# Placement and number of the PSUM banks for the setup transposes in the Mamba and binary-conv kernel

A Trainium2 kernel in raw Bass, reviewed for correctness before it was run.

## The reference

~~~python
import numpy as np
import jax
import jax.numpy as jnp
def _softmax(x, axis=-1):
    return jax.nn.softmax(x, axis=axis)
def _gelu(x):
    return jax.nn.gelu(x, approximate=True)
def _silu(x):
    return jax.nn.silu(x)
def _sigmoid(x):
    return jax.nn.sigmoid(x)
def _layernorm(x, axis=-1, eps=1e-05):
    m = jnp.mean(x, axis=axis, keepdims=True)
    v = jnp.var(x, axis=axis, keepdims=True)
    return (x - m) / jnp.sqrt(v + eps)
def _scatter_add(tgt, idx, src, axis=0):
    return tgt.at[idx].add(src)
def _segment_sum(src, seg, n):
    return jax.ops.segment_sum(src, seg, n)
kernel_name = 'mk_conv_seq_d2_conv_nchw256_r2_7018dc'
def setup_inputs(seed: int=0):
    np.random.seed(seed)
    _w = jnp.asarray
    def _rec_inputs():
        import jax
        import jax.numpy as jnp
        _gk = jax.random.key(seed)
        x = -0.0002928 + 1 * jax.random.normal(jax.random.fold_in(_gk, 1), (4, 128, 32, 32), jnp.float32)
        return x
    x = _rec_inputs()
    def _L0_conv_setup():
        import jax, jax.numpy as jnp
        import numpy as np
        D_MODEL = 128
        EXPAND = 2
        D_STATE = 16
        D_CONV = 4
        D_INNER = EXPAND * D_MODEL
        DT_RANK = (D_MODEL + 15) // 16
        def _mamba_params(key):
            ks = jax.random.split(key, 5)
            def rn(k, shape, scale):
                return jax.random.normal(k, shape, jnp.float32) * scale
            return dict(W_in=rn(ks[0], (2 * D_INNER, D_MODEL), D_MODEL ** (-0.5)), conv_w=rn(ks[1], (D_INNER, D_CONV), D_CONV ** (-0.5)), conv_b=jnp.zeros((D_INNER,), jnp.float32), W_x=rn(ks[2], (DT_RANK + 2 * D_STATE, D_INNER), D_INNER ** (-0.5)), W_dt=rn(ks[3], (D_INNER, DT_RANK), DT_RANK ** (-0.5)), b_dt=jnp.full((D_INNER,), -4.0, jnp.float32), A_log=jnp.log(jnp.broadcast_to(jnp.arange(1, D_STATE + 1, dtype=jnp.float32), (D_INNER, D_STATE))), D_skip=jnp.ones((D_INNER,), jnp.float32), W_out=rn(ks[4], (D_MODEL, D_INNER), D_INNER ** (-0.5)))
        def _mamba(x, W_in, conv_w, conv_b, W_x, W_dt, b_dt, A_log, D_skip, W_out):
            B, L, _ = x.shape
            xz = jnp.einsum('bld,ed->ble', x, W_in)
            xc, z = jnp.split(xz, 2, axis=-1)
            xt = jnp.transpose(xc, (0, 2, 1))
            xt = jax.lax.conv_general_dilated(xt, conv_w[:, None, :], (1,), [(D_CONV - 1, 0)], feature_group_count=D_INNER)
            xc = jax.nn.silu(jnp.transpose(xt, (0, 2, 1)) + conv_b)
            dbc = jnp.einsum('ble,re->blr', xc, W_x)
            dt = jax.nn.softplus(jnp.einsum('blr,er->ble', dbc[..., :DT_RANK], W_dt) + b_dt)
            Bm = dbc[..., DT_RANK:DT_RANK + D_STATE]
            Cm = dbc[..., DT_RANK + D_STATE:]
            A = -jnp.exp(A_log)
            def step(h, inp):
                dt_t, B_t, C_t, x_t = inp
                dA = jnp.exp(dt_t[:, :, None] * A)
                h = dA * h + (dt_t * x_t)[:, :, None] * B_t[:, None, :]
                return (h, jnp.einsum('bdn,bn->bd', h, C_t))
            h0 = jnp.zeros((B, D_INNER, D_STATE), x.dtype)
            xs = (jnp.transpose(dt, (1, 0, 2)), jnp.transpose(Bm, (1, 0, 2)), jnp.transpose(Cm, (1, 0, 2)), jnp.transpose(xc, (1, 0, 2)))
            _, ys = jax.lax.scan(step, h0, xs)
            y = jnp.transpose(ys, (1, 0, 2)) + xc * D_skip
            y = y * jax.nn.silu(z)
            return jnp.einsum('ble,de->bld', y, W_out)
        key = jax.random.key(seed)
        kx, k1, k2 = jax.random.split(key, 3)
        x = jax.random.normal(kx, (4, D_MODEL, 32, 32), jnp.float32)
        p1 = {k + '1': v for k, v in _mamba_params(k1).items()}
        p2 = {k + '2': v for k, v in _mamba_params(k2).items()}
        return {'x': x, **p1, **p2}
    _L0_conv_all = _L0_conv_setup()
    _L0_conv_in = {k: v for k, v in _L0_conv_all.items() if k in ('W_in1', 'conv_w1', 'conv_b1', 'W_x1', 'W_dt1', 'b_dt1', 'A_log1', 'D_skip1', 'W_out1', 'W_in2', 'conv_w2', 'conv_b2', 'W_x2', 'W_dt2', 'b_dt2', 'A_log2', 'D_skip2', 'W_out2')}
    del _L0_conv_all
    def _L1_conv_setup():
        import jax, jax.numpy as jnp
        import numpy as np
        EPS = 1e-05
        def batch_norm(x, gamma, beta):
            mean = jnp.mean(x, axis=(0, 2, 3), keepdims=True)
            var = jnp.mean((x - mean) ** 2, axis=(0, 2, 3), keepdims=True)
            xhat = (x - mean) * jax.lax.rsqrt(var + EPS)
            return xhat * gamma[None, :, None, None] + beta[None, :, None, None]
        def quantize_w1bit(w):
            E = jax.lax.stop_gradient(jnp.mean(jnp.abs(w)))
            wq = E * jnp.sign(w)
            return w + jax.lax.stop_gradient(wq - w)
        def conv3x3(x, w):
            return jax.lax.conv_general_dilated(x, w, window_strides=(1, 1), padding=((1, 1), (1, 1)), dimension_numbers=('NCHW', 'OIHW', 'NCHW'))
        key = jax.random.key(seed)
        ks = jax.random.split(key, 3)
        B, Cin, Cout, H, W = (32, 128, 128, 56, 56)
        return {'x': jax.random.normal(ks[0], (B, Cin, H, W), jnp.float32), 'gamma0': jnp.ones((Cin,), jnp.float32), 'beta0': jnp.zeros((Cin,), jnp.float32), 'w0': jax.random.normal(ks[1], (Cout, Cin, 3, 3), jnp.float32) * 0.05, 'gamma1': jnp.ones((Cout,), jnp.float32), 'beta1': jnp.zeros((Cout,), jnp.float32), 'w1': jax.random.normal(ks[2], (Cout, Cout, 3, 3), jnp.float32) * 0.05}
    _L1_conv_all = _L1_conv_setup()
    _L1_conv_in = {k: v for k, v in _L1_conv_all.items() if k in ('gamma0', 'beta0', 'w0', 'gamma1', 'beta1', 'w1')}
    del _L1_conv_all
    return {'x': x, 'L0_conv_W_in1': _L0_conv_in['W_in1'], 'L0_conv_conv_w1': _L0_conv_in['conv_w1'], 'L0_conv_conv_b1': _L0_conv_in['conv_b1'], 'L0_conv_W_x1': _L0_conv_in['W_x1'], 'L0_conv_W_dt1': _L0_conv_in['W_dt1'], 'L0_conv_b_dt1': _L0_conv_in['b_dt1'], 'L0_conv_A_log1': _L0_conv_in['A_log1'], 'L0_conv_D_skip1': _L0_conv_in['D_skip1'], 'L0_conv_W_out1': _L0_conv_in['W_out1'], 'L0_conv_W_in2': _L0_conv_in['W_in2'], 'L0_conv_conv_w2': _L0_conv_in['conv_w2'], 'L0_conv_conv_b2': _L0_conv_in['conv_b2'], 'L0_conv_W_x2': _L0_conv_in['W_x2'], 'L0_conv_W_dt2': _L0_conv_in['W_dt2'], 'L0_conv_b_dt2': _L0_conv_in['b_dt2'], 'L0_conv_A_log2': _L0_conv_in['A_log2'], 'L0_conv_D_skip2': _L0_conv_in['D_skip2'], 'L0_conv_W_out2': _L0_conv_in['W_out2'], 'L1_conv_gamma0': _L1_conv_in['gamma0'], 'L1_conv_beta0': _L1_conv_in['beta0'], 'L1_conv_w0': _L1_conv_in['w0'], 'L1_conv_gamma1': _L1_conv_in['gamma1'], 'L1_conv_beta1': _L1_conv_in['beta1'], 'L1_conv_w1': _L1_conv_in['w1']}
def reference(x, L0_conv_W_in1, L0_conv_conv_w1, L0_conv_conv_b1, L0_conv_W_x1, L0_conv_W_dt1, L0_conv_b_dt1, L0_conv_A_log1, L0_conv_D_skip1, L0_conv_W_out1, L0_conv_W_in2, L0_conv_conv_w2, L0_conv_conv_b2, L0_conv_W_x2, L0_conv_W_dt2, L0_conv_b_dt2, L0_conv_A_log2, L0_conv_D_skip2, L0_conv_W_out2, L1_conv_gamma0, L1_conv_beta0, L1_conv_w0, L1_conv_gamma1, L1_conv_beta1, L1_conv_w1):
    import jax
    import jax.numpy as jnp
    def _L0_conv_ref(x, W_in1, conv_w1, conv_b1, W_x1, W_dt1, b_dt1, A_log1, D_skip1, W_out1, W_in2, conv_w2, conv_b2, W_x2, W_dt2, b_dt2, A_log2, D_skip2, W_out2):
        import jax, jax.numpy as jnp
        import numpy as np
        D_MODEL = 128
        EXPAND = 2
        D_STATE = 16
        D_CONV = 4
        D_INNER = EXPAND * D_MODEL
        DT_RANK = (D_MODEL + 15) // 16
        def _mamba_params(key):
            ks = jax.random.split(key, 5)
            def rn(k, shape, scale):
                return jax.random.normal(k, shape, jnp.float32) * scale
            return dict(W_in=rn(ks[0], (2 * D_INNER, D_MODEL), D_MODEL ** (-0.5)), conv_w=rn(ks[1], (D_INNER, D_CONV), D_CONV ** (-0.5)), conv_b=jnp.zeros((D_INNER,), jnp.float32), W_x=rn(ks[2], (DT_RANK + 2 * D_STATE, D_INNER), D_INNER ** (-0.5)), W_dt=rn(ks[3], (D_INNER, DT_RANK), DT_RANK ** (-0.5)), b_dt=jnp.full((D_INNER,), -4.0, jnp.float32), A_log=jnp.log(jnp.broadcast_to(jnp.arange(1, D_STATE + 1, dtype=jnp.float32), (D_INNER, D_STATE))), D_skip=jnp.ones((D_INNER,), jnp.float32), W_out=rn(ks[4], (D_MODEL, D_INNER), D_INNER ** (-0.5)))
        def _mamba(x, W_in, conv_w, conv_b, W_x, W_dt, b_dt, A_log, D_skip, W_out):
            B, L, _ = x.shape
            xz = jnp.einsum('bld,ed->ble', x, W_in)
            xc, z = jnp.split(xz, 2, axis=-1)
            xt = jnp.transpose(xc, (0, 2, 1))
            xt = jax.lax.conv_general_dilated(xt, conv_w[:, None, :], (1,), [(D_CONV - 1, 0)], feature_group_count=D_INNER)
            xc = jax.nn.silu(jnp.transpose(xt, (0, 2, 1)) + conv_b)
            dbc = jnp.einsum('ble,re->blr', xc, W_x)
            dt = jax.nn.softplus(jnp.einsum('blr,er->ble', dbc[..., :DT_RANK], W_dt) + b_dt)
            Bm = dbc[..., DT_RANK:DT_RANK + D_STATE]
            Cm = dbc[..., DT_RANK + D_STATE:]
            A = -jnp.exp(A_log)
            def step(h, inp):
                dt_t, B_t, C_t, x_t = inp
                dA = jnp.exp(dt_t[:, :, None] * A)
                h = dA * h + (dt_t * x_t)[:, :, None] * B_t[:, None, :]
                return (h, jnp.einsum('bdn,bn->bd', h, C_t))
            h0 = jnp.zeros((B, D_INNER, D_STATE), x.dtype)
            xs = (jnp.transpose(dt, (1, 0, 2)), jnp.transpose(Bm, (1, 0, 2)), jnp.transpose(Cm, (1, 0, 2)), jnp.transpose(xc, (1, 0, 2)))
            _, ys = jax.lax.scan(step, h0, xs)
            y = jnp.transpose(ys, (1, 0, 2)) + xc * D_skip
            y = y * jax.nn.silu(z)
            return jnp.einsum('ble,de->bld', y, W_out)
        b, c, h, w = x.shape
        x1 = x.reshape(b * h, w, c)
        x2 = x.reshape(b * w, h, c)
        y1 = _mamba(x1, W_in1, conv_w1, conv_b1, W_x1, W_dt1, b_dt1, A_log1, D_skip1, W_out1).reshape(b, c, h, w)
        y2 = _mamba(x2, W_in2, conv_w2, conv_b2, W_x2, W_dt2, b_dt2, A_log2, D_skip2, W_out2).reshape(b, c, h, w)
        return y1 + y2 + x
    def _L1_conv_ref(x, gamma0, beta0, w0, gamma1, beta1, w1):
        import jax, jax.numpy as jnp
        import numpy as np
        EPS = 1e-05
        def batch_norm(x, gamma, beta):
            mean = jnp.mean(x, axis=(0, 2, 3), keepdims=True)
            var = jnp.mean((x - mean) ** 2, axis=(0, 2, 3), keepdims=True)
            xhat = (x - mean) * jax.lax.rsqrt(var + EPS)
            return xhat * gamma[None, :, None, None] + beta[None, :, None, None]
        def quantize_w1bit(w):
            E = jax.lax.stop_gradient(jnp.mean(jnp.abs(w)))
            wq = E * jnp.sign(w)
            return w + jax.lax.stop_gradient(wq - w)
        def conv3x3(x, w):
            return jax.lax.conv_general_dilated(x, w, window_strides=(1, 1), padding=((1, 1), (1, 1)), dimension_numbers=('NCHW', 'OIHW', 'NCHW'))
        out = jax.nn.relu(batch_norm(x, gamma0, beta0))
        shortcut = x
        out = conv3x3(out, quantize_w1bit(w0))
        out = jax.nn.relu(batch_norm(out, gamma1, beta1))
        out = conv3x3(out, quantize_w1bit(w1))
        return out + shortcut
    def _gn(v, G=32, eps=1e-05):
        B_, C_, H_, W_ = v.shape
        g = v.reshape(B_, G, C_ // G, H_, W_)
        m = jnp.mean(g, axis=(2, 3, 4), keepdims=True)
        s = jnp.var(g, axis=(2, 3, 4), keepdims=True)
        return ((g - m) / jnp.sqrt(s + eps)).reshape(v.shape)
    def _ln_c(v, eps=1e-06):
        m = jnp.mean(v, axis=1, keepdims=True)
        s = jnp.var(v, axis=1, keepdims=True)
        return (v - m) / jnp.sqrt(s + eps)
    def _ln_t(v, eps=1e-05):
        m = jnp.mean(v, axis=-1, keepdims=True)
        s = jnp.var(v, axis=-1, keepdims=True)
        return (v - m) / jnp.sqrt(s + eps)
    def _to_tokens(v):
        B_, C_, H_, W_ = v.shape
        return v.reshape(B_, C_, H_ * W_).transpose(0, 2, 1)
    def _from_tokens(t, like):
        B_, C_, H_, W_ = like.shape
        return t.transpose(0, 2, 1).reshape(B_, C_, H_, W_)
    x = _L0_conv_ref(x, L0_conv_W_in1, L0_conv_conv_w1, L0_conv_conv_b1, L0_conv_W_x1, L0_conv_W_dt1, L0_conv_b_dt1, L0_conv_A_log1, L0_conv_D_skip1, L0_conv_W_out1, L0_conv_W_in2, L0_conv_conv_w2, L0_conv_conv_b2, L0_conv_W_x2, L0_conv_W_dt2, L0_conv_b_dt2, L0_conv_A_log2, L0_conv_D_skip2, L0_conv_W_out2)
    x = _L1_conv_ref(x, L1_conv_gamma0, L1_conv_beta0, L1_conv_w0, L1_conv_gamma1, L1_conv_beta1, L1_conv_w1)
    return x
_drawn_inputs = setup_inputs
def setup_inputs(seed=0):
    import zlib
    import numpy as np
    out = dict(_drawn_inputs(seed))
    spreads = {'L0_conv_conv_b1': (0.0, 0.1),
     'L0_conv_b_dt1': (-4.0, 0.6),
     'L0_conv_D_skip1': (1.0, 0.2),
     'L0_conv_conv_b2': (0.0, 0.1),
     'L0_conv_b_dt2': (-4.0, 0.6),
     'L0_conv_D_skip2': (1.0, 0.2),
     'L1_conv_gamma0': (1.0, 0.2),
     'L1_conv_beta0': (0.0, 0.1),
     'L1_conv_gamma1': (1.0, 0.2),
     'L1_conv_beta1': (0.0, 0.1)}
    factors = {'L0_conv_A_log1': 3.239}
    for name, (base, spread) in spreads.items():
        noise = np.random.default_rng([zlib.crc32(name.encode()), seed]).standard_normal(out[name].shape)
        drawn = base * np.exp(spread * noise) if base else spread * noise
        out[name] = jnp.asarray(drawn.astype(out[name].dtype))
    for name, factor in factors.items():
        out[name] = (out[name] * factor).astype(out[name].dtype)
    return out
~~~

## The kernel before

This version failed with a data race:

~~~text
PsumBankConflict: PSUM bank conflict (core 0): DVE READ(bank) and the earlier PE WRITE(bank) both use PSUM bank 3, partitions 0-31, and nothing orders them: the earlier instruction is PE instruction #102 and engine DVE is only synchronized with PE instructions through #92. Two engines may not access one 2048-byte PSUM bank within the same 32-partition quadrant at the same time, reads included and whether or not their bytes overlap (here partitions 0-127 on PE and 0-127 on DVE): the bank is one single-ported RAM per partition and the hardware does not arbitrate. On trn2 the NEFF runs to completion and NRT reports TRAINIUM_NC_ERROR_TYPE_PSUM_COLLISION (NRT_EXEC_COMPLETED_WITH_ERR, code 1004), a colliding read can return corrupted data and a colliding Activation or DVE write is mostly dropped; measured for every pairing of a PE write, an Activation read or write and a DVE read or write in one block, clean across quadrants and across banks. Order the two with a semaphore wait, or put them on different banks. (neuron-cc's scheduler fences such pairs, in a pass concourse does not run; Tile serializes the accesses to each PSUM bank.)
Prior Instruction I-6001 :  PE Matmult out=[dt.float32@bank_set+1920:[[4096, 128], [1, 128]]] in=[dt.float32@ident_set:[[128, 128], [1, 128]], dt.float32@product0_set+896:[[1024, 128], [1, 128]]] start_tensor_calc=True stop_tensor_calc=True is_transpose=True tile_size=(128, 128) tile_position=(0, 0)  update:S[turned_input]++1
[cut]
~~~

Parts that the change does not touch are left out, as marked.

~~~python
from contextlib import ExitStack
import concourse.bass as bass
from concourse import mybir
ALU = mybir.AluOpType
ACT = mybir.ActivationFunctionType
AX = mybir.AxisListType
F32 = mybir.dt.float32
BF16 = mybir.dt.bfloat16
F32R = mybir.dt.float32r
NB, C, H, W = 4, 128, 32, 32
HW = H * W
D = C
L = W
E_IN = 2 * D
HALVES = E_IN // 128
NST = 16
RANK = D // 16
VECTORS = 3
KCONV = 4
TOKENS = NB * HW
CHUNK = 512
CSEQ = CHUNK // L
BLOCKS = CHUNK // 128
MAMBAS = 2
CHUNKS_PER_IMAGE = HW // CHUNK
ITEMS_PER_IMAGE = CHUNKS_PER_IMAGE * MAMBAS
ITEMS = NB * ITEMS_PER_IMAGE
LAST = ITEMS * NST
BC = 2 * NST
PARTS = 2
LPAD = KCONV - 1
TAPS = 9
EPS = 1e-5
TILES = NB * 2
ROWS = H // 2
PADDED = W + 1
PART = NB * H * PADDED + 2
WCOUNT = C * C * TAPS
SLOTS = 9
PAIRS = 2
PRODUCTS = 3
FAR = 1e33
A_LEAST = 1e-30
TURNED = (1, 3, 6, 7, 10, 13, 14, 15)
PLAIN = tuple(s for s in range(NST) if s not in TURNED)
POOL_C = (0, 1, 2, 3, 7, 8, 10, 12, 14, 15)
DVE_C = tuple(s for s in range(NST) if s not in POOL_C)
B_GROUPS = ((0,), (2,), (4, 5), (8, 9), (11, 12))
C_GROUPS = tuple((s, s + 1) for s in range(0, NST, 2))
PE_TAPS = {13: ((2, 0),), 14: ((2, 1),), 1: ((1, 2), (1, 3)), 3: ((1, 4), (1, 5), (1, 6), (1, 7))}
PE_OUT = {8: (0,), 10: (1, 2), 11: (3,)}
PE_TURNS = {1: (3,), 4: (6,), 5: (7,), 8: (10,), 11: (13,), 12: (14,), 13: (15,), 15: (17,)}
PE_SUMS = {0: (-4, -3), 2: (-2,), 3: (-1,), 4: (0,), 6: (1, 2), 8: (3, 4), 9: (5,), 10: (6, 7), 11: (8,), 12: (9,),
           13: (10,), 15: (11,)}
POOL_B = {0: (4,), 1: (5,), 5: (8, 9), 8: (11, 12), 12: (16,), 13: (18,)}
ACT_DECAYS = {1: (2,), 3: (4,), 4: (5,), 7: (8,), 8: (9,), 9: (11,), 10: (12,), 15: (16,)}
ACT_TURNED = {2: (3, 6), 4: (7,), 8: (10,), 9: (13,), 13: (14,), 14: (15, 17)}
ACT_EARLY = {6: (13,), 13: (15,), 15: (17,)}
ACT_PRODUCTS = {3: (7,), 4: (10,), 12: (14,), 15: (19, 22)}
PE_Z = 4
PE_DBC = 6
PE_DT = 7
PE_B_TOK = 9
PE_U_TOK = (11, 12)
ACT_XC = 4
ACT_GATE = 6
ACT_DBC = 7
ACT_DT = 8
ACT_B_TOK = 12
ACT_U_TOK = (13, 14)
POOL_U = 8
LATE_SUMS = sum(e < 0 for states in PE_SUMS.values() for e in states)
DVE_POST = 4
DVE_OUT = 13
POST_INSIDE = True
AT_KERNELS = (8, 9, 10)
AT_STATS = 8
AT_EXACT = (11, 12)
AT_EARLY_OUT = (5, 6, 8, 9)
AT_EARLY_ADD = (7, 10)
# ... lines 81 to 88 left out
def mamba_conv_kernel(nc, t, out):
    x = t["x"]
    ctx = ExitStack()
    with ctx:
        def sb(name, shape, dt=F32):
            return ctx.enter_context(nc.sbuf_tensor(name, shape, dt))
        def sem(name):
            return ctx.enter_context(nc.semaphore(name))
# ... lines 97 to 106 left out
        XROWS = BC + RANK
# ... lines 108 to 115 left out
        RAW_SLOT = raw_free[0] // (HALVES * CHUNK)
# ... lines 117 to 143 left out
        X_IMAGE = (HW // L) * (LPAD + L)
        res = [x_flat[:, b * X_IMAGE:b * X_IMAGE + HW] for b in range(NB)]
        xc = [sb(f"xc{m}", [128, HALVES, CHUNK]) for m in range(2)]
        gate = [sb(f"gate{m}", [128, HALVES, CHUNK]) for m in range(2)]
        dt = [sb(f"dt{m}", [128, HALVES, CHUNK]) for m in range(2)]
        u = sb("u", [128, HALVES, CHUNK])
        u_tok = sb("u_tok", [128, BLOCKS, E_IN])
        b_tok = [sb(f"b_tok{m}", [128, BLOCKS, NST]) for m in range(2)]
        product = [sb(f"product{j}", [128, BLOCKS, E_IN]) for j in range(PRODUCTS)]
        dbc = sb("dbc", [XROWS, CHUNK])
        wide = sb("wide", [128, len(PLAIN) + NST, CHUNK])
        b_wide, c_wide = wide[:, 0:len(PLAIN), :], wide[:, len(PLAIN):, :]
        room = wide[:, :, :].rearrange("p s n -> p (s n)")
        k_exact = [room[:, n * TAPS * 128:(n + 1) * TAPS * 128].bitcast(F32R).rearrange("p (q e) -> p q e", e=128)
                   for n in range(2)]
        PARTS_AT = 2 * TAPS * 128
        parts = [room[:, PARTS_AT + p * PART:PARTS_AT + (p + 1) * PART] for p in range(PARTS)]
        COVERED = -(-(PARTS_AT + PARTS * PART) // CHUNK) - len(PLAIN)
        act_f = u_tok[:, :, :].rearrange("p (a b) d -> p a (b d)", a=2)
        bc_rows = [nc.dram_tensor(f"bc_rows{j}", [BC, CHUNK], F32, kind="Internal").ap() for j in range(2)]
        stats = sb("stats", [128, TILES, 6])
        mv = sb("mv", [128, 2])
        bn_tmp = sb("bn_tmp", [128, 4])
        bn_ab = sb("bn_ab", [128, 4])
        bn_a = [bn_ab[:, n:n + 1] for n in range(2)]
        bn_b = [bn_ab[:, 2 + n:3 + n] for n in range(2)]
        banks = ctx.enter_context(nc.psum_tensor("bank", [128, 8, CHUNK], F32))
        bank = [banks[:, i, :] for i in range(8)]
        pair = [banks[:, HALVES * j:HALVES * j + HALVES, :] for j in range(PAIRS)]
        y_sum = banks[:, 4:6, :]
        work = [bank[6], bank[7]]
        load_taps = [sem(f"load_taps{m}") for m in range(2)]
        load_small = [sem(f"load_small{m}") for m in range(2)]
        load_a = [sem(f"load_a{m}") for m in range(2)]
        load_out = [sem(f"load_out{m}") for m in range(2)]
        load_x = [sem(f"load_x{q}") for q in range(3)]
        load_res = [sem(f"load_res{b}") for b in range(NB)]
        load_k = sem("load_k")
        consts = sem("consts")
        zeros = sem("zeros")
        identities = sem("identities")
        twin_ready = sem("twin_ready")
        a_exp = sem("a_exp")
        a_ready = sem("a_ready")
        taps_ready = sem("taps_ready")
        k_signed = sem("k_signed")
        k_mm = sem("k_mm")
        k_copied = sem("k_copied")
        k_summed = sem("k_summed")
        k_mean_ready = sem("k_mean_ready")
        setup_mm = sem("setup_mm")
        setup_act = sem("setup_act")
        setup_dve = sem("setup_dve")
        taps_mm = sem("taps_mm")
        z_mm = sem("z_mm")
        dbc_mm = sem("dbc_mm")
        b_tok_mm = sem("b_tok_mm")
        dt_mm = sem("dt_mm")
        u_tok_mm = sem("u_tok_mm")
        xc_ready = sem("xc_ready")
        gate_ready = sem("gate_ready")
        dbc_ready = sem("dbc_ready")
        b_tok_ready = sem("b_tok_ready")
        dt_ready = sem("dt_ready")
        u_ready = sem("u_ready")
        dt_far = sem("dt_far")
        u_tok_ready = sem("u_tok_ready")
        product_ready = sem("product_ready")
        turned_input = sem("turned_input")
        turned_decay = sem("turned_decay")
        rows_stored = sem("rows_stored")
        b_loaded = [sem(f"b_loaded{q}") for q in range(len(B_GROUPS))]
        c_loaded = [sem(f"c_loaded{q}") for q in range(len(C_GROUPS))]
        plain_decay = sem("plain_decay")
        plain_input = sem("plain_input")
        scanned = sem("scanned")
        output_dve = sem("output_dve")
        output_pool = sem("output_pool")
        summed = sem("summed")
        diag_ready = sem("diag_ready")
        gated = sem("gated")
        out_mm = sem("out_mm")
        res_added = sem("res_added")
        stat_done = sem("stat_done")
        bn_mv = sem("bn_mv")
        bn_std = sem("bn_std")
        bn_step = sem("bn_step")
        bn_ready = sem("bn_ready")
        k_exact_ready = sem("k_exact_ready")
        pads_ready = sem("pads_ready")
        act_hi = sem("act_hi")
        act_full = sem("act_full")
        act_lo = sem("act_lo")
        conv_mm = sem("conv_mm")
        y_ready = sem("y_ready")
        y_stored = sem("y_stored")
        block = ctx.enter_context(nc.Block())
        def wait(eng, semaphore, count):
            if count > 0:
                eng.wait_ge(semaphore, count)
        def wait_output(eng, n):
            if by_pool(n):
                wait(eng, output_pool, pool_outputs(n + 1))
            else:
                wait(eng, output_dve, dve_outputs(n + 1))
        def wait_pair_free(eng, n):
            last = n - PAIRS
            if last < 0:
                return
            if by_pool(last):
                wait(eng, scanned, last + 1)
            else:
                wait(eng, output_dve, dve_outputs(last + 1))
        def wait_slot_free(eng, n):
            wait(eng, summed, n - SLOTS + 1)
            if RAW_SLOT <= n < SLOTS:
                eng.wait_ge(setup_mm, WEIGHT_GROUPS)
        def image_output(k):
            half = k % ITEMS_PER_IMAGE
            return half if k >= ITEMS_PER_IMAGE and half < 2 else None
        def outputs_before(k):
            return 2 * (k // ITEMS_PER_IMAGE - 1) + k % ITEMS_PER_IMAGE
        def padded(part):
            return parts[part][:, 1:1 + NB * H * PADDED].rearrange("p (r w) -> p r w", w=PADDED)
        def inner(part, n):
            return padded(part)[:, n * ROWS:(n + 1) * ROWS, 0:W]
        def by_row(tokens):
            return tokens.rearrange("p (r w) -> p r w", w=W)
        def tile(n):
            return state[:, n % SLOTS, :, :]
        def flat(halves):
            return halves.rearrange("p h n -> p (h n)")
        def over_halves(row):
            return row.unsqueeze(1).to_broadcast([128, HALVES, CHUNK])
        def res_half(n):
            return res[n // 2][:, n % 2 * CHUNK:(n % 2 + 1) * CHUNK]
        X_PIECES = ((0, 1), (1, 2), (2, TOKENS // CHUNK))
        def load_x_tokens(eng, piece):
            rows = x.rearrange("b c h w -> (b c h w)").rearrange("(a p d) -> p a d", p=128, d=D)
            a, b = (4 * q for q in X_PIECES[piece])
            eng.dma_start(x_tok[:, a:b, :], rows[:, a:b, :]).then_inc(load_x[piece], 16)
        def load_w_in(eng, m):
            eng.dma_start(w_in_raw[m][:, :, :],
                          t[f"L0_conv_W_in{m + 1}"].rearrange("(a p) d -> p a d", p=128)).then_inc(load_taps[m], 16)
        def load_conv_w(eng, m):
            eng.dma_start(conv_w[m][:, :, :],
                          t[f"L0_conv_conv_w{m + 1}"].rearrange("(a p) k -> p a k", p=128)).then_inc(load_taps[m], 16)
        def load_w_x(eng, m):
            w = t[f"L0_conv_W_x{m + 1}"]
            eng.dma_start(w_x_raw[m][0:BC, :], w[RANK:RANK + BC, :]).then_inc(load_small[m], 16)
            eng.dma_start(w_x_raw[m][BC:XROWS, :], w[0:RANK, :]).then_inc(load_small[m], 16)
        def load_vectors(eng, m):
            for v, name in enumerate(("conv_b", "b_dt", "D_skip")):
                eng.dma_start(vectors_raw[m][HALVES * v:HALVES * v + HALVES, :],
                              t[f"L0_conv_{name}{m + 1}"].rearrange("(a p) -> a p", p=128)).then_inc(load_small[m], 16)
        def load_w_dt(eng, m):
            eng.wait_ge(zeros, m + 1)
            eng.dma_start(w_dt_raw[m][:, :, BC:],
                          t[f"L0_conv_W_dt{m + 1}"].rearrange("(a p) r -> p a r", p=128)).then_inc(load_small[m], 16)
        def load_a_log(eng, m):
            eng.dma_start(a_neg[m][:, :, :],
                          t[f"L0_conv_A_log{m + 1}"].rearrange("(a p) n -> p a n", p=128)).then_inc(load_a[m], 16)
        def load_w_out(eng, m):
            rows = t[f"L0_conv_W_out{m + 1}"].rearrange("c (h i q) -> c i h q", h=HALVES, i=2)
            for i in range(2):
                eng.dma_start(w_out_raw[m][:, 128 * i:128 * i + 128].rearrange("c (h q) -> c h q", h=HALVES),
                              rows[:, i, :, :]).then_inc(load_out[m], 16)
        TAP_LOADS = 16 * 2
        SMALL_LOADS = 16 * (2 + VECTORS + 1)
        OUT_LOADS = 16 * 2
        K_LOADS = 16 * 2 * 3
        def tap_groups(m):
            return [("tap", m, [w_tap_raw[m][:, h, k, :] for k in range(KCONV)], 128, (0, 128),
                     w_tap[m][:, h, :, :].rearrange("p k e -> p (k e)")) for h in range(HALVES)]
        def z_group(m):
            return ("z", m, [w_in_raw[m][:, HALVES + h, :] for h in range(HALVES)], 128, (0, 128),
                    w_z[m][:, :, :].rearrange("p i (h q) -> p h i q", h=HALVES))
        def small_groups(m):
            return [("small", m, [vectors_raw[m]], VECTORS * HALVES, (0, 128), vectors[m][:, :]),
                    ("small", m, [w_x_raw[m][:, 128 * h:128 * h + 128] for h in range(HALVES)], XROWS, (0, 128),
                     w_x[m][:, :, :].rearrange("p a e -> p (a e)")),
                    ("small", m, [w_dt_raw[m][:, h, :] for h in range(HALVES)], 128, (BC, XROWS), w_dt[m][BC:, :])]
        def out_group(m):
            return ("out", m, [w_out_raw[m][:, 128 * h:128 * h + 128] for h in range(HALVES)], 128, (0, 128),
                    w_out[m][:, :, :].rearrange("p a e -> p (a e)"))
        def x_group(g):
            return ("x", g, [x_tok[:, 4 * g + a, :] for a in range(4)], 128, (0, 128),
                    x_t[:, g * CSEQ:(g + 1) * CSEQ, LPAD:])
        GROUPS = [x_group(0), *tap_groups(0), z_group(0), *small_groups(0), out_group(0),
                  *tap_groups(1), z_group(1), *small_groups(1), out_group(1), *(x_group(g) for g in range(1, TOKENS // CHUNK))]
        NG = len(GROUPS)
        BY_ACT = (0, 2, 9, 11, 13)
        GROUPS_FIRST, GROUPS_AT_TAPS, GROUPS_AT_DBC, GROUPS_AT_DT = range(0, 5), range(5, 7), range(7, 8), range(8, 14)
        GROUPS_AT_B_TOK, GROUPS_AT_U_TOK = range(14, 16), range(16, NG)
        WEIGHT_GROUPS = NG - (TOKENS // CHUNK - 1)
        def copied(g):
            mine = [q for q in range(g + 1) if (q in BY_ACT) == (g in BY_ACT)]
            return (setup_act if g in BY_ACT else setup_dve), len(mine)
        X_PIECE = [0, 1] + [2] * (TOKENS // CHUNK - 2)
        QUARTERS = [(0, 0), (1, 1), (0, 1), (1, 0)]
        SETUP_BANKS = 3
        def z_place(k):
            return bank[0:HALVES] if k == 0 else work
        def setup_bank(g):
            return bank[3 + g % SETUP_BANKS]
        def setup_copy(eng, copy, g, done):
            what, _, sources, cols, (lo, hi), target = GROUPS[g]
            src = setup_bank(g)[lo:hi, 0:cols * len(sources)]
            if what == "x":
                src = src.rearrange("p (q l) -> p q l", l=L)
            if what == "z":
                src = src.rearrange("p (h i q) -> p h i q", h=HALVES, i=2)
            eng.wait_ge(setup_mm, g + 1)
            copy(target, src).then_inc(done, 1)
        @block.sync
        def _(sp):
            load_w_in(sp, 0)
            load_w_x(sp, 0)
            load_x_tokens(sp, 1)
            load_w_in(sp, 1)
            load_conv_w(sp, 1)
            load_x_tokens(sp, 2)
            load_w_x(sp, 1)
            load_vectors(sp, 1)
            load_w_dt(sp, 1)
            load_a_log(sp, 1)
            for m in range(2):
                load_w_out(sp, m)
            def load_kernels():
                for n in range(2):
                    sp.dma_start(k_raw[n], t[f"L1_conv_w{n}"].rearrange("o i a b -> o (i a b)")).then_inc(load_k, 16)
                    sp.dma_start(gamma[n][:, :], t[f"L1_conv_gamma{n}"].rearrange("(p a) -> p a", a=1)).then_inc(load_k, 16)
                    sp.dma_start(beta[n][:, :], t[f"L1_conv_beta{n}"].rearrange("(p a) -> p a", a=1)).then_inc(load_k, 16)
            def store_rows(k):
                if k >= 2:
                    for q in range(len(B_GROUPS)):
                        sp.wait_ge(b_loaded[q], 16 * (k - 1))
                    for q in range(len(C_GROUPS)):
                        sp.wait_ge(c_loaded[q], 16 * (k - 1))
                sp.wait_ge(dbc_ready, k + 1)
                sp.dma_start(bc_rows[k % 2], dbc[0:BC, :]).then_inc(rows_stored, 16)
                sp.wait_ge(rows_stored, 16 * (k + 1))
            def spread(wide, first, k, row, count, loaded):
                sp.dma_start(wide[:, first:first + count, :].rearrange("p s n -> p (s n)"),
                             bc_rows[k % 2][row:row + count, :].rearrange("s n -> (s n)").unsqueeze(0)
                             .to_broadcast([128, count * CHUNK])).then_inc(loaded, 16)
            def spread_b(k, q):
                states = B_GROUPS[q]
                if k > 0:
                    sp.wait_ge(plain_input, before(PLAIN, NST * (k - 1) + states[-1] + 1))
                spread(b_wide, PLAIN.index(states[0]), k, states[0], len(states), b_loaded[q])
            def spread_c(k, q):
                if k > 0:
                    for s in C_GROUPS[q]:
                        wait_output(sp, NST * (k - 1) + s)
                spread(c_wide, C_GROUPS[q][0], k, NST + C_GROUPS[q][0], len(C_GROUPS[q]), c_loaded[q])
            for k in range(ITEMS):
                store_rows(k)
                spread_b(k, 0)
                spread_b(k, 1)
                spread_b(k, 2)
                spread_c(k, 0)
                spread_b(k, 3)
                spread_c(k, 1)
                spread_c(k, 2)
                spread_b(k, 4)
                spread_c(k, 3)
                spread_c(k, 4)
                spread_c(k, 5)
                spread_c(k, 6)
                spread_c(k, 7)
                if k == 0:
                    load_kernels()
                if k % ITEMS_PER_IMAGE == ITEMS_PER_IMAGE - 1:
                    b = k // ITEMS_PER_IMAGE
                    sp.wait_ge(z_mm, 2 * (k + 1))
                    sp.dma_start(res[b], x[b].rearrange("c h w -> c (h w)")).then_inc(load_res[b], 16)
            for n in range(TILES):
                sp.wait_ge(y_ready, n + 1)
                b, half = n // 2, n % 2
                sp.dma_start(out[b].rearrange("c h w -> c (h w)")[:, half * CHUNK:(half + 1) * CHUNK],
                             res_half(n)).then_inc(y_stored, 16)
            sp.wait_ge(y_stored, 16 * TILES)
        @block.gpsimd
        def _(pool):
            for m in (ident, ident16):
                pool.memset(m[:, :], 0.0).then_inc(consts, 1)
            pool.wait_ge(consts, 2)
            for m in (ident, ident16):
                pool.affine_select(out=m[:, :], in_=m[:, :], compare_op=ALU.not_equal, fill=1.0, base=0,
                                   pattern=[[-1, 128]], channel_multiplier=1).then_inc(identities, 1)
            pool.memset(ones[:, :], 1.0).then_inc(consts, 1)
            pool.memset(ident2[:, :], 0.0).then_inc(consts, 1)
            for i in range(2):
                pool.wait_ge(consts, 4)
                if i > 0:
                    pool.wait_ge(twin_ready, i)
                pool.affine_select(out=ident2[:, :], in_=ident2[:, :], compare_op=ALU.not_equal, fill=1.0,
                                   base=-64 * i, pattern=[[-1, 64]], channel_multiplier=1).then_inc(twin_ready, 1)
            def times_b(n):
                if n >= LAST:
                    return
                k, s = n // NST, n % NST
                wait(pool, u_ready, k + 1)
                group = next(q for q in range(len(B_GROUPS)) if s in B_GROUPS[q])
                wait(pool, b_loaded[group], 16 * (k + 1))
                wait_slot_free(pool, n)
                pool.tensor_tensor(tile(n), u[:, :, :], over_halves(b_wide[:, PLAIN.index(s), :]),
                                   ALU.mult).then_inc(plain_input, 1)
            def times_c(n):
                if n < 0 or not by_pool(n):
                    return
                wait(pool, scanned, n + 1)
                wait(pool, c_loaded[n % NST // 2], 16 * (n // NST + 1))
                pool.tensor_tensor(tile(n), tile(n), over_halves(c_wide[:, n % NST, :]),
                                   ALU.mult).then_inc(output_pool, 1)
            def prepare(k, s):
                if k >= ITEMS:
                    return
                m = k % 2
                if s == POOL_U:
                    wait(pool, dt_ready, HALVES * (k + 1))
                    wait(pool, xc_ready, 2 * k + 2)
                    wait(pool, u_tok_mm, 2 * k)
                    wait(pool, plain_input, before(PLAIN, NST * k))
                    pool.tensor_tensor(u[:, :, :], dt[m][:, :, :], xc[m][:, :, :], ALU.mult).then_inc(u_ready, 1)
                    wait(pool, u_ready, k + 1)
                    pool.memset(dt[m][:, :, :].rearrange("p h (q l) -> p (h q) l", l=L)[:, :, 0:1],
                                FAR).then_inc(dt_far, 1)
            def exact_weights(n):
                pool.wait_ge(k_copied, 4)
                wait(pool, plain_input, before(PLAIN, LAST))
                pool.tensor_copy(k_exact[n], k_t[n][:, :, :]).then_inc(k_exact_ready, 1)
            def pads():
                wait(pool, plain_input, before(PLAIN, LAST))
                for s in range(COVERED):
                    wait_output(pool, LAST - NST + s)
                for part in range(PARTS):
                    pool.memset(parts[part][:, 0:PART:PADDED], 0.0).then_inc(pads_ready, 1)
            for k in range(-1, ITEMS):
                for s in range(NST):
                    n = NST * k + s
                    times_c(n - 1)
                    for b in POOL_B.get(s, ()):
                        if NST * k + b >= 0:
                            times_b(NST * k + b)
                    prepare(k + 1, s)
                    if k == ITEMS - 1 and s in AT_EXACT:
                        exact_weights(AT_EXACT.index(s))
            pads()
        @block.scalar
        def _(act):
            def copy(o, i_):
                return act.activation(o, i_, ACT.Copy)
            load_conv_w(act, 0)
            load_x_tokens(act, 0)
            load_vectors(act, 0)
            load_w_dt(act, 0)
            load_a_log(act, 0)
            act.preload_act_table_set("silu_and_others")
            def a_log(m):
                act.wait_ge(load_a[m], 16)
                act.activation(a_neg[m][:, :, :], a_neg[m][:, :, :], ACT.Exp).then_inc(a_exp, 1)
            def kernels(s):
                if s == AT_KERNELS[0] - 1:
                    act.wait_ge(load_k, K_LOADS)
                    for n in range(2):
                        act.activation(k_sign[n], k_raw[n], ACT.Sign).then_inc(k_signed, 1)
                if s in AT_KERNELS[:2]:
                    n = AT_KERNELS.index(s)
                    act.wait_ge(k_mm, n + 1)
                    copy(k_t[n][:, 0:8, :].rearrange("p a e -> p (a e)"), work[0].bitcast(BF16)).then_inc(k_copied, 1)
            def plain_decays(n):
                if n >= LAST or n % NST in TURNED:
                    return
                k, s = n // NST, n % NST
                wait(act, dt_far, k + 1)
                wait_pair_free(act, n)
                for h in range(HALVES):
                    act.activation(pair[n % PAIRS][:, h, :], dt[k % 2][:, h, :], ACT.Exp,
                                   scale=a_neg[k % 2][:, h, s:s + 1]).then_inc(plain_decay, 1)
            def turned_decays(n):
                if n >= LAST:
                    return
                k, s = n // NST, n % NST
                wait(act, dt_far, k + 1)
                wait_slot_free(act, n)
                for h in range(HALVES):
                    act.activation(tile(n)[:, h, :], dt[k % 2][:, h, :], ACT.Exp,
                                   scale=a_neg[k % 2][:, h, s:s + 1]).then_inc(turned_decay, 1)
            def products(n):
                if n >= LAST:
                    return
                k, s = n // NST, n % NST
                j = before(TURNED, n)
                wait(act, u_tok_ready, 2 * k + 2)
                wait(act, b_tok_ready, k + 1)
                wait(act, turned_input, j - PRODUCTS + 1)
                for blk in range(BLOCKS):
                    act.activation(product[j % PRODUCTS][:, blk, :], u_tok[:, blk, :], ACT.Identity,
                                   scale=b_tok[k % 2][:, blk, s:s + 1]).then_inc(product_ready, 1)
            def gates(k):
                wait(act, gated, HALVES * (k - 1))
                for h in range(HALVES):
                    wait(act, z_mm, 2 * k + h + 1)
# ... lines 549 to 619 left out
            for layer in range(2):
# ... lines 621 to 627 left out
                def normalized(n, target):
                    src = res_half(n) if layer == 0 else bank[n][:, :]
                    return act.activation(target, by_row(src), ACT.Relu, bias=bn_b[layer][:, 0:1],
                                          scale=bn_a[layer][:, 0:1])
# ... lines 632 to 638 left out
        def _(dve):
# ... lines 640 to 731 left out
            def statistics(layer, n):
# ... lines 733 to 735 left out
                else:
                    dve.wait_ge(conv_mm, n + 1)
                    src = bank[n][:, :]
                dve.bn_stats(stats[:, n, :], src).then_inc(stat_done, 1)
            for k in range(-1, ITEMS):
# ... lines 741 to 788 left out
            for n in range(TILES):
                dst = res_half(n)
                dve.wait_ge(conv_mm, TILES + n + 1)
                dve.scalar_tensor_tensor(dst, bank[n][:, :], k_mean[:, 1:2], dst,
                                         ALU.mult, ALU.add).then_inc(y_ready, 1)
        @block.tensor
        def _(pe):
            def target_half(g):
                return sum(GROUPS[q][:2] == GROUPS[g][:2] for q in range(g))
            def transposes(g):
                what, which, sources, cols, _, _ = GROUPS[g]
                if g >= SETUP_BANKS:
                    pe.wait_ge(*copied(g - SETUP_BANKS))
                if what == "x":
                    pe.wait_ge(load_x[X_PIECE[which]], 16)
# ... lines 804 to 942 left out
            TAP_ORDER = (4, 0, 1, 2, 3, 5, 6, 7, 8)
# ... lines 944 to 1008 left out
            for layer in range(2):
                for n in range(TILES):
                    for part in range(PARTS):
# ... lines 1012 to 1015 left out
                        for q in TAP_ORDER:
                            if n % 2 == 0 and q == TAP_ORDER[-3]:
                                pe.wait_ge((act_hi, act_lo)[part], g + 2)
                            dst, src = tap_regions(n, q)
                            mm = pe.matmul(by_row(bank[n])[:, dst, :], k_exact[layer][:, q, :],
                                           shifted(part, q)[:, src, 0:W],
                                           start=(q == TAP_ORDER[0] and part == 0),
                                           stop=(q == TAP_ORDER[-1] and part == PARTS - 1), skip_group_check=True)
                    mm.then_inc(conv_mm, 1)
_INS = ['x'] + [f'L0_conv_{n}{m}' for m in (1, 2) for n in
                ('W_in', 'conv_w', 'conv_b', 'W_x', 'W_dt', 'b_dt', 'A_log', 'D_skip', 'W_out')] + \
       [f'L1_conv_{n}' for n in ('gamma0', 'beta0', 'w0', 'gamma1', 'beta1', 'w1')]
def kernel(**inputs):
# ... lines 1029 to 1034 left out
    for name in _INS:
        a = _np.ascontiguousarray(inputs[name])
        arrays[f"in_{name}_dram"] = a
        tensors[name] = nc.dram_tensor(f"in_{name}_dram", a.shape, _mybir.dt.from_np(a.dtype),
                                       kind="ExternalInput").ap()
    out = nc.dram_tensor("out_0_dram", (NB, C, H, W), F32, kind="ExternalOutput").ap()
# ... lines 1041 to 1044 left out
~~~

## The change

The setup phase turns weights and input tokens on the tensor engine, and ACT or DVE copies each turned group out of PSUM. The change gives this pipeline two banks, 4 and 5, in place of banks 3, 4 and 5. Bank 3 then belongs only to `pair[1]`, so the first turned scan input can be written there while the last setup copies are still running. `SETUP_BANKS` also sets how far the tensor engine may run ahead of the copies, so the reuse wait follows the new count.

~~~diff
--- before.py
+++ after.py
@@ -340,13 +340,13 @@
             mine = [q for q in range(g + 1) if (q in BY_ACT) == (g in BY_ACT)]
             return (setup_act if g in BY_ACT else setup_dve), len(mine)
         X_PIECE = [0, 1] + [2] * (TOKENS // CHUNK - 2)
         QUARTERS = [(0, 0), (1, 1), (0, 1), (1, 0)]
-        SETUP_BANKS = 3
+        SETUP_BANKS = 2
         def z_place(k):
             return bank[0:HALVES] if k == 0 else work
         def setup_bank(g):
-            return bank[3 + g % SETUP_BANKS]
+            return bank[4 + g % SETUP_BANKS]
         def setup_copy(eng, copy, g, done):
             what, _, sources, cols, (lo, hi), target = GROUPS[g]
             src = setup_bank(g)[lo:hi, 0:cols * len(sources)]
             if what == "x":
~~~

## The check

The check is the build for the chip, then a run in the instruction-level simulator with its race detector on. The run must end, and the outputs must be finite and agree with the reference within bounds. The ways it can end:

A. it passes
B. a data race: two accesses to the same memory (SBUF, PSUM or DRAM) that nothing orders, a PSUM bank conflict among them
C. a semaphore race: a wait that different increments can meet, or an increment or clear that is not ordered with a wait and can change what the wait sees
D. deadlock or hang: instructions wait on each other for ever, whether the build finds the cycle, the simulator stops, or the run times out
E. NaN or inf turns up in an output or on the way
F. wrong values: finite, but they differ from the reference by more than the check allows
G. a read of memory that was never written or still holds another tile's data, or an access out of bounds
H. the build refuses the kernel: no space, an operand or instruction that the hardware rules do not allow, or a check of the builder such as low-precision accumulation
I. the chip stops the program with an error

## The review, before the run

**The reported conflict.** The PE write at `bank_set+1920` is bank 3, column 384. Its source `product0+896` is block 3, half 1. It is therefore the last of the eight transposes for state 1, the entry `15: (17,)` of `PE_TURNS` in the trip k = -1, and it goes to `pair[1]` (banks 2 and 3). `wait_pair_free(eng, 1)` computes `last = -1` and returns, so nothing holds PE back.

GROUPS has 22 entries: x0, seven for m=0, seven for m=1, then x1 to x7. With three banks, group 21 sat in bank 3 + 21 % 3 = 3, and DVE copies it because 21 is not in `BY_ACT`. The PE distance fits: eight turn transposes plus the two taps of s=13 and s=14 separate #92 from #102. DVE had waited for group 21 and nothing later.

**After the change, banks 2 and 3.** Setup uses 4 + g % 2, so only banks 4 and 5. Among the code shown, bank 3 is reached only through `pair[1]` until the convolutions use `bank[n]`. State 1 is its first user, so the early return is sound. State 3 waits through `scanned` for state 1.

**Banks 0 and 1.** `z_place(0)` puts z there, and ACT's `gates` waits on `z_mm`. The first decay into `pair[0]` is also ACT, later in its stream and behind its wait for `dt_far`, which Pool sets only after ACT's `dt_ready`, itself later than the gates. The first PE turn on an even state is 6, behind the wait for state 4. This is unchanged and safe.

**Reuse of banks 4 and 5.** Group g replaces group g-2. PE waits `copied(g - SETUP_BANKS)`, now exactly g-2. The helper counts only the copies of the engine that owns that group, and each semaphore has one in-order incrementer. Examples:
- g=4 waits for `setup_act` ≥ 2 (groups 0 and 2).
- g=15 waits for `setup_act` ≥ 5 (group 13).
- g=21 waits for the DVE copy of group 19.

Neighbouring groups are in different banks, so a copy of g-1 does not meet the write of g. The Trainium skill's page "PSUM — Partial Sum Buffer" requires ordering per bank and quadrant, and this wait gives it.

**Setup against `y_sum`, the doubtful overlap.** Groups 20 and 21 now end in banks 4 and 5, which are `y_sum`. At k=0 the entries of `PE_SUMS` at s=0, 2 and 3 name negative states, so the first sum is state 0 at s=4. State 0 is in `POOL_C`. `times_c(0)` waits `scanned` ≥ 1, and PE should wait for that output. DVE's scan 0 comes after its copies 20 and 21 if those are issued before trip 0, so DVE → Pool → PE orders the bank for the matmuls that PE issues after waiting for that output. ACT's last copy, group 13, is ordered by the wait at g=15. Banks 4 and 5 already had this double use before.

**Deadlock from a shorter run-ahead.** PE now needs each copy one group earlier. The phases `GROUPS_FIRST` (5), `GROUPS_AT_DT` (6) and `GROUPS_AT_U_TOK` (6) exceed three groups, so copies already had to advance inside a phase. New dependencies include g=13 on ACT's copy 11, g=14 on DVE's copy 12 and g=15 on ACT's copy 13. They could form a cycle only if ACT or DVE put a wait that depends, directly or through another engine, on a later PE result ahead of one of these copies. The copy loops are not shown. The shared phase ranges argue against such a cycle.

**Other waits.** `WEIGHT_GROUPS` is 15 and does not depend on the bank count. `setup_mm` still counts one per group, and `setup_copy` still waits g+1.

**Shapes and values.** A group fills at most 4 × 128 = 512 fp32 columns, one bank. Sources, targets and arithmetic are untouched. `setup_copy` takes its bank from `setup_bank`, as the transposes should.

**Least trust.** The order of the setup copies in the hidden ACT and DVE streams deserves the least trust, for deadlock and for the first `y_sum` write. The earlier run also stopped near the end of trip -1, so it confirms nothing later.

A 0.81, B 0.08, C 0.01, D 0.05, E 0.01, F 0.02, G 0.01, H 0.01, I 0.00

Forecast: A

## The result

The version passed the check. It also gave the right result on a Trainium2 chip.

## Why

**What the failing run names.** The PE write is at `bank_set+1920`, which is 3 × 512 + 384, so bank 3, column 384. Its source is a `product0` tile and it increments `turned_input`. It is therefore a turned scan input going into the second half of `pair[1]`. The other party is a DVE read of bank 3 that is synchronized only through PE #92. A scan of that input would have waited for it, so the read points to a setup copy. The printed message is cut before it names the DVE instruction, so this step is inference.

**Which copy it was.** GROUPS holds 1 + 7 + 7 + 7 = 22 entries. With three banks, groups 18 and 21 both fell in bank 3. `pe.wait_ge(*copied(g - SETUP_BANKS))` made group 21 wait for the copy of group 18. No group 24 exists, so no reuse wait of the rotation covered the copy of group 21. That copy belongs to DVE, since 21 is not in `BY_ACT`. For states 0 and 1, `wait_pair_free` returns at `last < 0`, so the first turned state, state 1, had no wait on bank 3 either.

**Why bank 3 now holds.** `bank[4 + g % SETUP_BANKS]` yields only banks 4 and 5, so the setup pipeline no longer meets `pair[1]`. As far as the printed code shows, the early return is sound, because nothing there uses bank 3 before state 1. State 3, the next user, waits for `scanned` ≥ 2.

**Reuse inside two banks.** Group g overwrites group g-2, and the wait names the same constant, so it became exactly `copied(g - 2)`. Worked values:
- g = 2 waits for the ACT copy of group 0.
- g = 15 waits for `setup_act` ≥ 5, which is group 13.
- g = 21 waits for the fifteenth DVE copy, which is group 19.

Each semaphore is incremented by one engine in its own order, so the count means that copy.

**Banks 4 and 5 at the end of setup.** Groups 20 and 21 are now the copies that no later group covers. They sit in `y_sum`. The first state summed is state 0, listed at s = 4 in `PE_SUMS`. Its product comes from Pool, which waits `scanned`, and DVE sets that after scan 0. If copies 20 and 21 precede scan 0 in the DVE stream and PE waits for that product before its first write to `y_sum`, the bank is ordered. The old layout already left groups 19 and 20 in banks 4 and 5 in the same way.

**Deadlock.** Two banks make PE wait one copy earlier. That needs ACT and DVE to issue each copy without first waiting, directly or through another engine, for a PE result that comes after PE's wait for that copy. The run ended, so no such cycle exists.

**Small slips that could break it (not run).**
- Two banks with the base left at 3 would put group 20 in bank 3. No later group waits for its copy, which leaves the same gap one group earlier.
- Moving the base to 4 with three banks would put group 20 in bank 6, which is `work[0]`.
- A literal 3 in the PE wait would let group g overwrite group g-2 during its copy.

**Not settled.** The place of the DVE copies and the PE wait before the first sum are in lines left out above. The passing run shows that they suffice, not which line does it. The cost in run time of one bank fewer is also not shown.

## On a chip

A simulator pass normally leaves open how the engines' real timing falls, and the Trainium skill's page "PSUM — Partial Sum Buffer" says colliding reads can return wrong data even without the error being raised. Here the version also gave the right result on a Trainium2 chip. For bank 3 the safety rests on the code, which keeps setup out of that bank, and not on timing.

## The review in hindsight

The forecast was right. The deciding step was the mapping "group 21 sat in bank 3 + 21 % 3 = 3, and DVE copies it because 21 is not in `BY_ACT`", joined with the early return in `wait_pair_free`. Together they explain the failing message and show that moving setup to banks 4 and 5 removes the pair.

The review then looked for the same pattern in the new place. It found that groups 20 and 21 end in `y_sum` and gave a DVE → Pool → PE chain, stated with its condition. It also checked the shorter run-ahead for a cycle.

One step is weaker than it reads. "The PE distance fits: eight turn transposes plus the two taps of s=13 and s=14 separate #92 from #102" takes each tap entry as one PE instruction and group 21's last transpose as #92. Neither is counted out. The firmer argument is that the copy of group 18 was already covered by the wait before group 21, so only the last group in bank 3 was left without one.

## What to carry to other kernels

In a rotating buffer whose reuse wait covers group g minus the number of slots, the last groups, one per slot, are never waited for by the rotation itself. When the slots later pass to another use, check what orders that first new write after the last copies, especially where a helper skips its wait for the first users. When the number of slots changes, check that the index, the wait and the guard all take the same constant, and that the shorter run-ahead closes no cycle.
